# A change to a kernel

A Trainium2 kernel in raw Bass. Each change is traced through the code before it is run; then its result is given, and at the end why.

## The inputs

From the reference program:

~~~python
kernel_name = 'mk_flamingo_gated_d1_seqx_r2_4541a5'
~~~

The reference program's inputs, by name, type and shape:

~~~text
x: float32 [32, 224, 512]
ctx_768: float32 [32, 750, 384]
mask_BxS_bk0: bool [32, 224]
g_xattn: float32 [1]
g_ffn: float32 [1]
L0_xattn_Wq: float32 [512, 512]
L0_xattn_Wkv: float32 [1024, 384]
L0_ffn_w1: float32 [2048, 512]
L0_ffn_b1: float32 [2048]
L0_ffn_w2: float32 [512, 2048]
L0_ffn_b2: float32 [512]
~~~

## The kernel

This version passes the check below. Parts that the changes do not touch are left out, as marked.

~~~python
from contextlib import ExitStack
import concourse.bass as bass
from concourse import mybir
F32, F32R = mybir.dt.float32, mybir.dt.float32r
BF16, F16 = mybir.dt.bfloat16, mybir.dt.float16
I32, U8 = mybir.dt.int32, mybir.dt.uint8
ALU = mybir.AluOpType
ACT = mybir.ActivationFunctionType
AX = mybir.AxisListType
LN_EPS = 1e-5
RMS_EPS = 1e-5
CLIP = 1e-5
# ... lines 13 to 16 left out
def gated_cross_attention_bit_ffn(nc, x, ctx_t, mask_row, mask_col, g_xattn, g_ffn,
                                  wq_t, wkv_t, w1_t, b1, w2_t, b2, out):
    B, S, D = x.shape
    C, M = ctx_t.shape[1], ctx_t.shape[2]
    F = w1_t.shape[1]
    H = 16
# ... lines 23 to 27 left out
    HPG = 128 // HD
    NG = H // HPG
    NP = H // 2
# ... lines 31 to 33 left out
    MJ = 6
    MC = M // MJ
    MH = MJ // 2
# ... lines 37 to 47 left out
    assert 2 * DC == QTR and DC * F == FC * D and QTR % 2 == 0 and HPG == 4 and NG == 4 and CC == 3
# ... lines 49 to 51 left out
    with outer:
        def sem(name):
            return outer.enter_context(nc.semaphore(name))
        def allocator(stack):
            return lambda name, shape, dt=F32: stack.enter_context(nc.sbuf_tensor(name, shape, dt))
# ... lines 57 to 64 left out
        psum = outer.enter_context(nc.psum_tensor("psum", [128, 8, BANK], F32))
# ... lines 66 to 123 left out
        k_h, k_l = sb("k_h", [128, NG, M], F32R), sb("k_l", [128, NG, M], F32R)
# ... lines 125 to 132 left out
        q_h, q_l = sb("q_h", [128, 2, NG, 2, RM], F32R), sb("q_l", [128, 2, NG, 2, RM], F32R)
# ... lines 134 to 138 left out
        o_t = sb("o_t", [128, NG, RM])
# ... lines 140 to 156 left out
        ps_pt = [[psum[0:MC, 2 * e + hf, 0:MH * RP] for hf in range(2)] for e in range(2)]
        ps_proj = [psum[:, 4 + i, :] for i in range(2)]
        ps_xt = psum[:, 4, 0:DC * RP]
        ps_q = psum[:, 5, 0:NG * RP].rearrange("p (g n) -> p g n", g=NG)
        ps_o = psum[:, 6, 0:NG * RM].rearrange("p (g n) -> p g n", g=NG)
        ps_den = psum[0:RM, 6, NG * RP:NG * RP + 2 * NP]
# ... lines 163 to 198 left out
        a_kl, a_va, a_vd = main.kl, main.va, main.vd
        a_wuse, a_wsum, a_wmm, a_wmean = sem("a_wuse"), sem("a_wsum"), sem("a_wmm"), sem("a_wmean")
# ... lines 201 to 206 left out
        class Path:
            def __init__(self, slot):
# ... lines 209 to 215 left out
                self.pt, self.pa, self.pd = sem(f"p{slot}_pt"), sem(f"p{slot}_pa"), sem(f"p{slot}_pd")
                self.o, self.oe = sem(f"p{slot}_o"), sem(f"p{slot}_oe")
                self.rows, self.on = sem(f"p{slot}_rows"), sem(f"p{slot}_on")
            def primed(self):
                return (self.x, self.st, self.mv, self.rstd, self.xn, self.xt, self.xe, self.q, self.qh, self.ql,
                        self.s, self.max, self.exp, self.pt, self.pa, self.pd, self.o, self.oe, self.rows, self.on)
        last, rest = Path(0), Path(1)
        ONE = 1
        primed = (*main.primed(), *last.primed(), a_w, a_wuse, a_wsum, a_wmm, a_wmean, c_st, *aside.primed(), *rest.primed())
# ... lines 225 to 247 left out
        def batches(eng, period, middle, final, first=0, hint=False, peeled=0):
            period(-1, 1, -1, False)
            for b in range(2 * first):
                period(b, b, 0, False)
            with loop(eng, first, B // 4, hint) as t:
                for j in range(2):
                    period(eng.snap(2 * t + j), j, t, False)
            middle()
            for b in range(B // 2, B // 2 + 2 * peeled):
                period(b, b % 2, B // 4, True)
            with loop(eng, B // 4 + peeled, B // 2 - 1, hint) as t:
                for j in range(2):
                    period(eng.snap(2 * t + j), j, t, True)
            period(B - 2, 0, B // 2 - 1, True)
            final()
# ... lines 263 to 339 left out
        with nc.Block() as block:
            @block.sync
            def _(sp):
# ... lines 343 to 362 left out
                def results(b):
                    sp.wait_ge(last.on, b + 1 + ONE)
# ... lines 365 to 406 left out
                def slow(b, n):
# ... lines 408 to 410 left out
                    with sp.Fori(0, NBLK) as k:
# ... lines 412 to 415 left out
                        sp.wait_ge(rest.on, i + 1 + ONE)
# ... lines 417 to 513 left out
                sp.wait_ge(main.k, 2 * NG * B + ONE)
# ... lines 515 to 530 left out
            def _(pool):
# ... lines 532 to 591 left out
                def period(b, j, t, late):
                    ffn = not isinstance(b, int) or b >= 1
                    if j == 0 and more_pairs(t, 1):
                        rstd(last, t + 1)
                    if ffn:
                        for h in range(2):
                            summed(b - 1, h)
                        for h in range(2):
                            centred(b - 1, h)
                    if loads_ahead(b):
                        split_y(b + 2, j)
                    if ffn:
                        for h in range(2):
                            rounded(b - 1, h)
                    if late:
                        weights(b)
                def middle():
                    pool.wait_ge(a_wmean, 4 + ONE)
# ... lines 610 to 637 left out
                def final():
                    weights(B - 1)
                    for h in range(2):
                        summed(B - 2, h)
                    step(1, 1, 0)
# ... lines 643 to 653 left out
                batches(pool, period, middle, final, 1)
                run_steps(pool, step, EARLY, NT + LAG + 1)
            @block.scalar
            def _(act):
# ... lines 658 to 688 left out
                def k_half(m, par, g, hf, f=main):
                    s0, s1 = KH[hf]
                    act.wait_ge(f.k, 2 * NG * m + (2 * g + hf + 1) + ONE)
                    act.activation(k_h[:, g, s0:s1], ps_proj[k_bank[par][g, hf]][:, 0:s1 - s0], ACT.Copy).then_inc(f.kh, 1)
                def v_chunk(m, par, slot, i, f=main):
                    act.wait_ge(f.v, MJ * m + i + 1 + ONE)
                    act.activation(v[:, slot, i, :], ps_proj[v_bank[par][i]][0:MC], ACT.Copy).then_inc(f.va, 1)
# ... lines 696 to 700 left out
                def first_half(p, n1, g, e):
                    act.wait_ge(p.pt, n1 + (2 * (2 * g + e) + 1))
                    act.activation(prob_t[:, g % 2, e, 0:MH, :].rearrange("p j n -> p (j n)"), ps_pt[e][0],
                                   ACT.Copy).then_inc(p.pa, 1)
                def even(b, t):
                    n0, n1, m = b * NP + ONE, b * (2 * NP) + ONE, b + 1
                    softmax(last, n0, 0, 0)
                    v_chunk(m, 0, 1, 0)
# ... lines 709 to 715 left out
                    v_chunk(m, 0, 1, 2)
# ... lines 717 to 729 left out
                    v_chunk(m, 0, 1, 4)
# ... lines 731 to 738 left out
                def odd(b, t, attends, projects):
                    n0, n1, m = b * NP + ONE, b * (2 * NP) + ONE, b + 1
                    if projects:
                        turned(last, t + 1)
                    if attends:
                        softmax(last, n0, 0, 0)
                        softmax(last, n0, 0, 1)
                    if projects:
                        v_chunk(m, 1, 0, 0)
                        k_half(m, 1, 0, 0)
                    if attends:
# ... lines 750 to 753 left out
                    if projects:
                        k_half(m, 1, 0, 1)
                        v_chunk(m, 1, 0, 2)
                    if attends:
                        first_half(last, n1, 1, 0)
                        first_half(last, n1, 1, 1)
                    if projects:
# ... lines 761 to 764 left out
                    if attends:
                        softmax(last, n0, 2, 0)
                    if projects:
                        k_half(m, 1, 1, 1)
                    if attends:
# ... lines 770 to 772 left out
                    if attends:
                        first_half(last, n1, 2, 0)
                        first_half(last, n1, 2, 1)
                    if projects:
                        v_chunk(m, 1, 0, 4)
                    if attends:
                        softmax(last, n0, 3, 0)
                        softmax(last, n0, 3, 1)
                    if projects:
                        k_half(m, 1, 2, 0)
                        heads(last, t + 1)
                    if attends:
                        first_half(last, n1, 3, 0)
                        first_half(last, n1, 3, 1)
                    if projects:
# ... lines 788 to 790 left out
                def period(b, j, t, late):
                    if j == 0:
                        even(b, t)
                    else:
                        odd(b, t, has_part(b), projects_ahead(b))
# ... lines 796 to 829 left out
                def final():
                    b = B - 1
                    n0, n1 = b * NP + ONE, b * (2 * NP) + ONE
                    for g in range(NG - 1):
                        for e in range(2):
                            softmax(last, n0, g, e)
                        for e in range(2):
                            first_half(last, n1, g, e)
                    for e in range(2):
                        softmax(last, n0, NG - 1, e)
                    gelu(0, 0, 0)
                    gelu(0, 0, 1)
                    squares(0, 0)
                    gelu(1, 1, 0)
                    gelu(1, 1, 1)
                    integers(1, 1)
                    squares(1, 1)
                def slow(b, n):
# ... lines 848 to 851 left out
                    v_chunk(n, 0, 0, 0, aside)
                    k_half(n, 0, 0, 0, aside)
                    k_half(n, 0, 0, 1, aside)
                    v_chunk(n, 0, 0, 2, aside)
                    k_half(n, 0, 1, 0, aside)
                    k_half(n, 0, 1, 1, aside)
                    v_chunk(n, 0, 0, 4, aside)
                    for g in range(2, NG):
                        for hf in range(2):
                            k_half(n, 0, g, hf, aside)
                    with act.Fori(0, NBLK) as k:
# ... lines 863 to 866 left out
                        for g in range(NG):
# ... lines 868 to 875 left out
                batches(act, period, lambda: None, final)
                run_steps(act, step, EARLY, NT + LAG)
            @block.vector
            def _(dve):
# ... lines 880 to 903 left out
                    dve.bn_aggr(x_mv[:], x_stats[:]).then_inc(p.mv, 1)
                    dve.sem_clear(own_dve)
                def normalise(p, n, col):
                    at_ = slice(col, col + 1) if isinstance(col, int) else bass.ds(col, 1)
                    dve.wait_ge(p.rstd, n + 1 + ONE)
                    dve.tensor_tensor(x_keep[:], x_rstd[:], mcol[:, at_], ALU.mult).then_inc(own_dve, 1)
                    dve.wait_ge(own_dve, 1)
                    dve.tensor_scalar(p.buf[:], p.buf[:], x_mv[:, 0:1], x_keep[:], ALU.subtract, ALU.mult).then_inc(p.xn, 1)
                    dve.sem_clear(own_dve)
                def heads(p, n):
                    dve.wait_ge(p.qh, 4 * (n + 1) + ONE)
                    for s in range(2):
                        for e in range(2):
                            dve.scalar_tensor_tensor(out=q_l[:, s, :, e, :], in0=ps_q[:, :, RM * s:RM * s + RM],
                                                     scalar=head_col[:, e:e + 1], in1=q_h[:, s, :, e, :].bitcast(F32),
                                                     op0=ALU.mult, op1=ALU.subtract).then_inc(p.ql, 1)
                def negated_max(p, n0, g, e):
                    i = 2 * g + e
                    dve.wait_ge(p.s, n0 + (i + 1))
                    dve.tensor_reduce(nmax[:, i:i + 1], ps_score[e][0:RP], AX.X, ALU.max, negate=True).then_inc(p.max, 1)
                def k_half(m, par, g, hf, f=main):
                    s0, s1 = KH[hf]
                    dve.wait_ge(f.kh, 2 * NG * m + (2 * g + hf + 1) + ONE)
                    dve.tensor_tensor(k_l[:, g, s0:s1], ps_proj[k_bank[par][g, hf]][:, 0:s1 - s0],
                                      k_h[:, g, s0:s1].bitcast(F32), ALU.subtract).then_inc(f.kl, 1)
                def v_chunk(m, par, slot, i, f=main):
                    dve.wait_ge(f.v, MJ * m + i + 1 + ONE)
                    dve.tensor_copy(v[:, slot, i, :], ps_proj[v_bank[par][i]][0:MC]).then_inc(f.vd, 1)
                def second_half(p, n1, g, e):
                    dve.wait_ge(p.pt, n1 + (2 * (2 * g + e) + 2))
                    dve.tensor_copy(prob_t[:, g % 2, e, MH:MJ, :].rearrange("p j n -> p (j n)"), ps_pt[e][1]).then_inc(p.pd, 1)
                def heads_out(p, n, g):
                    dve.wait_ge(p.o, NG * n + g + 1 + ONE)
                    dve.tensor_copy(o_t[:, g, :], ps_o[:, g, :]).then_inc(p.oe, 1)
                def divided(p, n, stored):
                    dve.wait_ge(p.rows, n + 1 + ONE)
                    dve.reciprocal(rden[:], ps_den).then_inc(own_dve, 1)
                    dve.wait_ge(own_dve, 1)
                    dve.tensor_scalar(rden[:], rden[:], gates[0:RM, 0:1], 1.0, ALU.mult, ALU.mult).then_inc(own_dve, 1)
                    dve.wait_ge(own_dve, 2)
                    dve.wait_ge(p.st, stored)
                    dve.tensor_tensor(attn[:].rearrange("p (m e d) -> p m e d", m=NP, e=2),
                                      ps_rows.rearrange("p (m e d) -> p m e d", m=NP, e=2),
                                      rden[:].rearrange("p (e m a) -> p m e a", e=2, a=1).to_broadcast([RM, NP, 2, HD]),
                                      ALU.mult).then_inc(p.on, 1)
                    dve.sem_clear(own_dve)
                def x1_moments(q, h, f=main, w=0):
                    dve.wait_ge(f.x1, 2 * q + h + 1)
                    ffn_moments(dve, h, own_dve, f.mom, w)
                def x1_peak(q, h, f=main, w=0):
                    dve.wait_ge(f.xc, 2 * q + h + 1)
                    ffn_peak(dve, h, f.max, w)
                def weights(b):
                    dve.wait_ge(a_w, 16 * (b + 1) + ONE)
                    dve.tensor_reduce(w_sums[:, bass.ds(b, 1)], w_part[:], AX.X, ALU.add,
                                      apply_absolute_value=True).then_inc(a_wuse, 1)
                moments(last, 0, 32 + ONE)
                dve.wait_ge(a_mask, 32)
                dve.tensor_copy(mcol[:], mcol8[:]).then_inc(a_mcol, 1)
                for c in range(CC):
                    dve.wait_ge(a_yh, c + 1 + ONE)
                    dve.tensor_tensor(y_l[:, 0, c, :], y[:, c, :], y_h[:, 0, c, :].bitcast(F32), ALU.subtract).then_inc(a_yl, 1)
                dve.wait_ge(a_mcol, 1)
                normalise(last, 0, RB)
                for n, i in enumerate((1, 0)):
                    w = slice(D * i, D * i + D)
                    dve.wait_ge(a_whi, n + 1)
                    dve.tensor_tensor(wkv_l[:, :, w], wkv_raw[:, :, w], wkv_h[:, :, w].bitcast(F32), ALU.subtract).then_inc(a_wlo, 1)
                def even(b, t, late):
                    n0, n1, m = b * NP + ONE, b * (2 * NP) + ONE, b + 1
                    ffn = not isinstance(b, int) or b >= 1
                    if more_pairs(t, 1):
                        moments(last, t + 1, 32 * (t + 2) + ONE)
                    negated_max(last, n0, 0, 0)
                    negated_max(last, n0, 0, 1)
                    if more_pairs(t, 1):
                        normalise(last, t + 1, (t + 1) * (2 * NBLK) + RB)
                    second_half(last, n1, 0, 0)
                    k_half(m, 0, 0, 0)
                    second_half(last, n1, 0, 1)
# ... lines 984 to 990 stand in the diff
                    second_half(last, n1, 1, 0)
                    second_half(last, n1, 1, 1)
                    k_half(m, 0, 1, 0)
                    if ffn:
# ... lines 995 to 1000 stand in the diff
                    k_half(m, 0, 1, 1)
                    v_chunk(m, 0, 1, 3)
                    second_half(last, n1, 2, 0)
                    second_half(last, n1, 2, 1)
                    if ffn:
                        for h in range(2):
# ... lines 1007 to 1019 stand in the diff
                def odd(b, t, late, attends, projects):
                    n0, n1, m = b * NP + ONE, b * (2 * NP) + ONE, b + 1
                    if attends:
                        negated_max(last, n0, 0, 0)
                        negated_max(last, n0, 0, 1)
                    if projects:
                        k_half(m, 1, 0, 0)
                    if attends:
                        second_half(last, n1, 0, 0)
                        second_half(last, n1, 0, 1)
                    if projects:
                        v_chunk(m, 1, 0, 1)
# ... lines 1032 to 1038 stand in the diff
                        x1_moments(b - 1, 0)
                        second_half(last, n1, 1, 0)
                        second_half(last, n1, 1, 1)
                    if projects:
                        k_half(m, 1, 1, 0)
                    if attends:
# ... lines 1045 to 1050 stand in the diff
                    if projects:
                        k_half(m, 1, 1, 1)
                        v_chunk(m, 1, 0, 3)
                    if attends:
                        second_half(last, n1, 2, 0)
                        second_half(last, n1, 2, 1)
                        for h in range(2):
# ... lines 1058 to 1064 stand in the diff
                        second_half(last, n1, 3, 0)
                        second_half(last, n1, 3, 1)
                    if projects:
# ... lines 1068 to 1073 stand in the diff
                        k_half(m, 1, 3, 0)
                    if attends:
                        divided(last, b, 32 * b + ONE)
                    if projects:
                        k_half(m, 1, 3, 1)
                def period(b, j, t, late):
                    if j == 0:
                        even(b, t, late)
                    else:
                        odd(b, t, late, has_part(b), projects_ahead(b))
                def middle():
                    dve.tensor_reduce(w_sum[:], w_sums[:, 0:4 * DC].rearrange("p (i c) -> p i c", i=2), AX.X, ALU.add).then_inc(a_wsum, 1)
                    dve.wait_ge(a_wmm, 1 + ONE)
                    dve.tensor_scalar(w_mean[:], ps_w, 1.0 / (F * D), CLIP, ALU.mult, ALU.max).then_inc(a_wmean, 1)
                    dve.wait_ge(a_wmean, 1 + ONE)
                    dve.reciprocal(w_scale[:], w_mean[:]).then_inc(a_wmean, 1)
                    dve.wait_ge(a_wmean, 2 + ONE)
                    for i in range(2):
                        at_ = B // 2 + B // 4 * i
                        dve.tensor_copy(w_cols[:, at_:at_ + B // 4], w_scale[:, i:i + 1].to_broadcast([128, B // 4])).then_inc(a_wmean, 1)
                    dve.wait_ge(a_wmean, 4 + ONE)
                    dve.wait_ge(a_gate, 1)
                    dve.tensor_scalar(gelu_in[:], w_mean[:, 0:1], 1.0 / LEVELS, 1.0, ALU.mult, ALU.mult).then_inc(a_wmean, 1)
                    dve.tensor_scalar(bias_out[:], w_scale[:, 0:1], LEVELS, 1.0, ALU.mult, ALU.mult).then_inc(a_wmean, 1)
                    dve.tensor_scalar(y_out[:], w_mean[:, 1:2], 1.0 / LEVELS, gates[:, 1:2], ALU.mult, ALU.mult).then_inc(a_wmean, 1)
                    dve.wait_ge(a_wmean, 7 + ONE)
                def widened(s, j, u, i):
                    slot, n = ring_at(j, u, 0, RING)
# ... lines 1102 to 1159 left out
                def final():
                    b = B - 1
                    n0, n1 = b * NP + ONE, b * (2 * NP) + ONE
                    negated_max(last, n0, 0, 0)
                    negated_max(last, n0, 0, 1)
                    second_half(last, n1, 0, 0)
                    second_half(last, n1, 0, 1)
                    inputs(0, 0)
                    negated_max(last, n0, 1, 0)
                    negated_max(last, n0, 1, 1)
                    dve.wait_ge(b_bias, 16)
                    dve.tensor_scalar(b1_row[:], b1_row[:], bias_out[:], 1.0, ALU.mult, ALU.mult).then_inc(b_b1, 1)
                    heads_out(last, b, 0)
                    second_half(last, n1, 1, 0)
                    second_half(last, n1, 1, 1)
                    inputs(1, 1)
                    dve.wait_ge(b_b1, 1)
                    widened(0, 0, 0, 0)
                    negated_max(last, n0, 2, 0)
                    negated_max(last, n0, 2, 1)
                    heads_out(last, b, 1)
                    second_half(last, n1, 2, 0)
                    second_half(last, n1, 2, 1)
                    widened(0, 0, 0, 1)
                    negated_max(last, n0, 3, 0)
                    negated_max(last, n0, 3, 1)
                    heads_out(last, b, 2)
                    for e in range(2):
                        second_half(last, n1, 3, e)
                        dve.wait_ge(last.pt, n1 + (2 * (2 * 3 + e) + 1))
                        dve.tensor_copy(prob_t[:, 1, e, 0:MH, :].rearrange("p j n -> p (j n)"), ps_pt[e][0]).then_inc(last.pa, 1)
                    widened(1, 1, 0, 0)
                    inputs(2, 2)
                    heads_out(last, b, 3)
                    peak(0, 0)
                    widened(1, 1, 0, 1)
                    divided(last, b, 32 * b + ONE)
                    columns(1, 1)
                    peak(1, 1)
                def slow(b, n):
                    k_half(n, 0, 0, 0, aside)
                    v_chunk(n, 0, 0, 1, aside)
# ... lines 1202 to 1204 left out
                    v_chunk(n, 0, 0, 3, aside)
                    k_half(n, 0, 2, 0, aside)
                    v_chunk(n, 0, 0, 5, aside)
# ... lines 1208 to 1210 left out
                    with dve.Fori(0, NBLK) as k:
# ... lines 1212 to 1216 left out
                        for g in range(NG):
# ... lines 1218 to 1221 left out
                            heads_out(rest, i, g)
# ... lines 1223 to 1231 left out
                batches(dve, period, middle, final, 1)
                run_steps(dve, step, EARLY, NT + TURN)
            @block.tensor
            def _(pe):
# ... lines 1236 to 1246 left out
                def query(p, m):
                    pe.wait_ge(p.xe, m + 1 + ONE)
                    for g in range(NG):
# ... lines 1250 to 1253 left out
                def scores(p, slot, g):
                    for n, (qs, ks) in enumerate(((q_h, k_h), (q_h, k_l), (q_l, k_h))):
                        for s0, s1 in SEGS:
                            for e in range(2):
                                r = slice(PW * e, PW * e + PW)
                                mm = pe.matmul(ps_score[e][0:RP, s0:s1], qs[r, slot, g, :, :].rearrange("p e r -> p (e r)"),
                                               ks[r, g, s0:s1], start=(n == 0), stop=(n == 2))
                                if n == 2 and s1 == M:
                                    mm.then_inc(p.s, 1)
                def k_half(par, slot, g, hf, chunks=range(CC), f=main):
                    s0, s1 = KH[hf]
                    w = slice(128 * g, 128 * g + 128)
                    out_ = ps_proj[k_bank[par][g, hf]][:, 0:s1 - s0]
                    for c in chunks:
                        for n, (ws, ys) in enumerate(((wkv_h, y_h), (wkv_h, y_l), (wkv_l, y_h))):
                            mm = pe.matmul(out_, ws[:, c, w], ys[:, slot, c, s0:s1],
                                           start=(c == 0 and n == 0), stop=(c == CC - 1 and n == 2))
                    if c == CC - 1:
                        mm.then_inc(f.k, 1)
                def v_chunk(par, slot, i, f=main):
                    mcols = slice(MC * i, MC * i + MC)
                    out_ = ps_proj[v_bank[par][i]][0:MC]
                    for c in range(CC):
                        for n, (ys, ws) in enumerate(((y_h, wkv_h), (y_h, wkv_l), (y_l, wkv_h))):
                            mm = pe.matmul(out_, ys[:, slot, c, mcols], ws[:, c, D:],
                                           start=(c == 0 and n == 0), stop=(c == CC - 1 and n == 2))
                    mm.then_inc(f.v, 1)
                def turn_prob(p, n0, g, e):
                    i = 2 * g + e
                    pe.wait_ge(p.exp, n0 + (i + 1))
                    for hf in range(2):
                        for j in range(MH):
                            jj = MH * hf + j
                            mm = pe.transpose(ps_pt[e][hf][:, RP * j:RP * j + RP], prob[:, e, MC * jj:MC * jj + MC], ident[0:RP, 0:RP])
                        mm.then_inc(p.pt, 1)
                def weighted(p, n0, slot, g):
                    pe.wait_ge(p.pa, n0 + (2 * g + 2))
                    pe.wait_ge(p.pd, n0 + (2 * g + 2))
                    for j in range(MJ):
                        for h in range(HPG):
                            w = 128 * g + HD * h
                            mm = pe.matmul(ps_o[HD * h:HD * h + HD, g, :], v[:, slot, j, w:w + HD],
                                           prob_t[:, g % 2, h // 2, j, RM * (h % 2):RM * (h % 2) + RM],
                                           start=(j == 0), stop=(j == MJ - 1))
                    mm.then_inc(p.o, 1)
                def turn_out(p, n, g):
                    pe.wait_ge(p.oe, NG * n + g + 1 + ONE)
                    pe.sem_inc(met_pe, 1)
                    pe.transpose(ps_rows[:, 128 * g:128 * g + 128], o_t[:, g, :], ident[:])
                def sums(p):
                    for e in range(2):
                        mm = pe.matmul(ps_den[:, NP * e:NP * e + NP], ident[0:RP, RM * e:RM * e + RM], den[:],
                                       start=True, stop=True)
                    mm.then_inc(p.rows, 1)
                def even(b, means):
                    n0, m = b * NP + ONE, b + 1
                    k0 = 2 * NG * m + ONE
                    pe.wait_ge(last.ql, 2 * b + 4 + ONE)
                    pe.wait_ge(a_kl, k0 - (2 * NG - 2))
                    pe.wait_ge(last.pa, n0)
                    pe.wait_ge(last.pd, n0)
                    scores(last, 0, 0)
                    if means:
                        pe.wait_ge(a_wsum, 1 + ONE)
                        pe.matmul(ps_w, ones[:], w_sum[:], start=True, stop=True).then_inc(a_wmm, 1)
                    pe.wait_ge(a_yl, CC * (b + 2) + ONE)
                    pe.wait_ge(a_kl, k0 - 1)
                    v_chunk(0, 1, 0)
                    pe.wait_ge(a_kl, k0)
                    k_half(0, 1, 0, 0)
                    turn_prob(last, n0, 0, 0)
                    turn_prob(last, n0, 0, 1)
                    pe.wait_ge(a_va, MH * m + 1 + ONE)
                    v_chunk(0, 1, 1)
# ... lines 1328 to 1338 stand in the diff
                    v_chunk(0, 1, 2)
                    turn_prob(last, n0, 1, 0)
# ... lines 1341 to 1350 stand in the diff
                    pe.wait_ge(a_kl, k0 + 3)
                    v_chunk(0, 1, 3)
                    turn_prob(last, n0, 2, 0)
# ... lines 1354 to 1364 stand in the diff
                    v_chunk(0, 1, 5)
                    pe.wait_ge(a_kl, k0 + 5)
                    k_half(0, 1, 2, 1)
                    turn_prob(last, n0, 3, 0)
# ... lines 1369 to 1378 stand in the diff
                    pe.sem_inc(a_yfree, 1)
                def odd(b, t, attends, projects):
                    n0, m = b * NP + ONE, b + 1
                    k0 = 2 * NG * m + ONE
                    if attends:
                        pe.wait_ge(a_kl, k0 - (2 * NG - 2))
                        pe.wait_ge(last.pa, n0)
                        pe.wait_ge(last.pd, n0)
                        scores(last, 1, 0)
                        pe.wait_ge(a_kl, k0 - 1)
                    if projects:
                        turn(last, t + 1)
                        pe.wait_ge(a_yl, CC * (b + 2) + ONE)
                        pe.wait_ge(a_kl, k0)
                        pe.wait_ge(a_wlo, 1)
                        v_chunk(1, 0, 0)
                        pe.wait_ge(a_wlo, 2)
                        pe.wait_ge(last.xe, t + 2 + ONE)
                        k_half(1, 0, 0, 0)
                    if attends:
                        pe.wait_ge(a_kl, k0)
                        turn_prob(last, n0, 0, 0)
                        turn_prob(last, n0, 0, 1)
                    if projects:
                        pe.wait_ge(a_va, MH * m + 1 + ONE)
                        v_chunk(1, 0, 1)
                    if attends:
# ... lines 1406 to 1431 stand in the diff
                        k_half(1, 0, 1, 1)
                        pe.wait_ge(a_kl, k0 + 3)
                        v_chunk(1, 0, 3)
                    if attends:
                        turn_prob(last, n0, 2, 0)
                        turn_prob(last, n0, 2, 1)
                    if projects:
# ... lines 1439 to 1449 stand in the diff
                        pe.wait_ge(a_va, MH * m + 3 + ONE)
                        pe.wait_ge(a_wqs, 1)
                        query(last, t + 1)
                    if attends:
                        turn_prob(last, n0, 3, 0)
                        turn_prob(last, n0, 3, 1)
                    if projects:
# ... lines 1457 to 1463 stand in the diff
                        k_half(1, 0, 2, 1)
                        pe.wait_ge(a_vd, MH * m + 3 + ONE)
                        k_half(1, 0, 3, 0)
# ... lines 1467 to 1472 stand in the diff
                        k_half(1, 0, 3, 1, (2,))
                    pe.sem_inc(a_yfree, 1)
                def period(b, j, t, late):
                    if j == 0:
                        even(b, isinstance(b, int) and b == B // 2)
                    else:
                        odd(b, t, has_part(b), projects_ahead(b))
                def low_halves(t, n):
                    return t.bitcast(F16).rearrange("p (n e) -> p n e", e=2)[:, 128 * n:128 * n + 128, 0]
                def widened(s, j, i):
                    if i == 0:
                        pe.wait_ge(t_xe, s + 1)
                    if is_early(s):
                        if s > 0 or i > 0:
                            pe.wait_ge(t_he, 2 * s + i)
                    elif exists(s - 1):
                        pe.wait_ge(t_he, 2 * (s - 1) + i + 1)
                    out_ = ps_h_early if is_early(s) else ps_h[i]
                    for o in range(2):
                        at_ = FU * i + BANK * o
                        for c in range(DC):
                            mm = pe.matmul(out_[:, BANK * o:BANK * o + BANK], xq_t[:, j % 2, 128 * c:128 * c + 128],
                                           w1_q[:, c, at_:at_ + BANK], start=(c == 0), stop=(c == DC - 1))
                    mm.then_inc(t_h, 1)
                def inputs(k, j, u):
                    slot, n = ring_at(j, u, 0, 4)
                    pe.wait_ge(b_xq[slot], 16 * n)
# ... lines 1500 to 1505 left out
                def step(s, j, u):
                    if is_step(s, EARLY):
                        pe.wait_ge(last.pa, NP * B + ONE)
                        pe.wait_ge(last.pd, NP * B + ONE)
# ... lines 1510 to 1522 left out
                    if is_step(s, EARLY):
                        pe.wait_ge(last.on, B + ONE)
# ... lines 1525 to 1536 left out
                def final():
                    b = B - 1
                    n0, k0 = b * NP + ONE, 2 * NG * B + ONE
                    pe.wait_ge(a_kl, k0 - (2 * NG - 2))
                    pe.wait_ge(last.pa, n0)
                    pe.wait_ge(last.pd, n0)
                    scores(last, 1, 0)
                    pe.wait_ge(a_kl, k0)
                    turn_prob(last, n0, 0, 0)
                    turn_prob(last, n0, 0, 1)
                    pe.wait_ge(last.on, b + ONE)
                    inputs(0, 0, 0)
                    pe.wait_ge(last.pa, n0 + 2)
                    pe.wait_ge(last.pd, n0 + 2)
                    scores(last, 1, 1)
                    pe.wait_ge(a_va, MH * B + ONE)
                    pe.wait_ge(a_vd, MH * B + ONE)
                    pe.wait_ge(a_wuse, 3 * (B // 4) + ONE)
                    widened(0, 0, 0)
                    weighted(last, n0, 1, 0)
                    turn_prob(last, n0, 1, 0)
                    turn_prob(last, n0, 1, 1)
                    turn_out(last, b, 0)
                    inputs(1, 1, 0)
                    pe.wait_ge(last.pa, n0 + 4)
                    pe.wait_ge(last.pd, n0 + 4)
                    scores(last, 1, 2)
                    widened(0, 0, 1)
                    pe.wait_ge(t_xe, 2)
                    weighted(last, n0, 1, 1)
                    turn_prob(last, n0, 2, 0)
                    turn_prob(last, n0, 2, 1)
                    turn_out(last, b, 1)
                    pe.wait_ge(last.pa, n0 + 6)
                    pe.wait_ge(last.pd, n0 + 6)
                    scores(last, 1, 3)
                    widened(1, 1, 0)
                    weighted(last, n0, 1, 2)
                    turn_prob(last, n0, 3, 0)
                    turn_prob(last, n0, 3, 1)
                    turn_out(last, b, 2)
                    inputs(2, 2, 0)
                    pe.wait_ge(t_xe, 3)
                    weighted(last, n0, 1, 3)
                    widened(1, 1, 1)
                    turn_out(last, b, 3)
                    sums(last)
                def slow(b, n):
                    k0, v0 = pe.snap(n * (2 * NG) + ONE), pe.snap(n * MH + ONE)
                    pe.wait_ge(aside.yl, CC * (n + 1) + ONE)
                    v_chunk(0, 1, 0, aside)
                    k_half(0, 1, 0, 0, f=aside)
                    pe.wait_ge(aside.va, v0 + 1)
                    v_chunk(0, 1, 1, aside)
                    pe.wait_ge(aside.kl, k0 + 1)
                    k_half(0, 1, 0, 1, f=aside)
                    pe.wait_ge(aside.vd, v0 + 1)
                    v_chunk(0, 1, 2, aside)
                    pe.wait_ge(aside.kl, k0 + 2)
# ... lines 1596 to 1598 left out
                    pe.wait_ge(aside.kl, k0 + 3)
                    v_chunk(0, 1, 3, aside)
                    pe.wait_ge(aside.kl, k0 + 4)
                    v_chunk(0, 1, 4, aside)
# ... lines 1603 to 1605 left out
                    v_chunk(0, 1, 5, aside)
                    pe.wait_ge(aside.kl, k0 + 5)
# ... lines 1608 to 1610 left out
                    pe.wait_ge(aside.kl, k0 + 6)
                    k_half(0, 1, 3, 1, f=aside)
                    pe.sem_inc(aside.yfree, 1)
                    pe.wait_ge(aside.kl, k0 + 2 * NG)
                    pe.wait_ge(aside.va, v0 + MH)
                    pe.wait_ge(aside.vd, v0 + MH)
                    pe.sem_inc(met_pe, 1)
                    with pe.Fori(0, NBLK) as k:
                        i = pe.snap(n * NBLK + k)
                        n0 = pe.snap(i * NP + ONE)
                        turn(rest, i)
                        query(rest, i)
                        pe.wait_ge(rest.ql, 4 * (i + 1) + ONE)
                        for g in range(NG):
                            pe.wait_ge(rest.pa, n0 + 2 * g)
                            pe.wait_ge(rest.pd, n0 + 2 * g)
                            scores(rest, 0, g)
                            for e in range(2):
                                turn_prob(rest, n0, g, e)
                            weighted(rest, n0, 0, g)
                            turn_out(rest, i, g)
                        sums(rest)
                        pe.wait_ge(rest.on, i + 1 + ONE)
                        pe.sem_inc(met_pe, 1)
                def slow_first():
                    pe.wait_ge(a_wlo, 2)
                    pe.wait_ge(a_wqs, 1)
                def slow_finish(n):
                    pe.wait_ge(s_done, 1)
                slow_pe.each(B, slow_first, slow, slow_finish)
# ... lines 1641 to 1649 stand in the diff
           L0_ffn_w1, L0_ffn_b1, L0_ffn_w2, L0_ffn_b2):
    import numpy as np
    import concourse.bacc as bacc
    from concourse.bass_utils import run_bass_kernel_spmd
    mask = np.asarray(mask_BxS_bk0)
    batches, queries = mask.shape
    laid_out = dict(
        x=x, ctx_t=np.transpose(ctx_768, (0, 2, 1)),
        mask_row=mask.reshape(1, -1), mask_col=mask.reshape(batches * 4, queries // 4).T,
        g_xattn=g_xattn, g_ffn=g_ffn, wq_t=np.transpose(L0_xattn_Wq), wkv_t=np.transpose(L0_xattn_Wkv),
        w1_t=np.transpose(L0_ffn_w1), b1=L0_ffn_b1, w2_t=np.transpose(L0_ffn_w2), b2=L0_ffn_b2)
    nc = bacc.Bacc("TRN2", target_bir_lowering=False, num_devices=1)
    arrays, args = {}, []
    for name in _LAUNCH:
        a = np.ascontiguousarray(laid_out[name])
        arrays["in_" + name] = a
        args.append(nc.dram_tensor("in_" + name, a.shape, mybir.dt.from_np(a.dtype), kind="ExternalInput").ap())
    out = nc.dram_tensor("out_rows", x.shape, F32, kind="ExternalOutput").ap()
    gated_cross_attention_bit_ffn(nc, *args, out)
    done = run_bass_kernel_spmd(nc, [arrays], core_ids=[0])
    return done.results[0]["out_rows"]
~~~

## The check

Each version is built for the chip and then run in the instruction-level simulator with its race detector on. The run must end, and the outputs must be finite and agree with the reference within bounds. A version can fail by a data race, a semaphore race, a deadlock, NaN or inf, wrong values, a read of memory that it has not written, or a refusal by the build. The simulator fills memory that was never written with NaN and refuses most reads of bytes that still belong to an earlier tile. The race detector takes semaphore waits and drains, with what follows from them, as order. Queue order serves between TensorE's matmuls and transposes, except in the row-tile case below; on another engine it does not order a compute instruction's write after an earlier compute instruction's read, whatever the distance. It also counts as data races, when nothing orders them, two engines on one PSUM bank and 32-partition quadrant, reads included; two matmuls from different row tiles of one tiling mode into one bank and quadrant; and two Pool instructions in which different Q7 cores both read or both write the same 16 partitions, the cores being counted from each operand's start partition. A wait on an engine's compute instruction covers its earlier compute instructions. Most reads of SBUF or PSUM bytes last written under another tensor's name are refused, padding included.

## Change 1, to the kernel above

~~~diff
--- before.py
+++ after.py
@@ -984,7 +984,6 @@
                     v_chunk(m, 0, 1, 1)
                     negated_max(last, n0, 1, 0)
                     negated_max(last, n0, 1, 1)
-                    heads_out(last, b, 0)
                     k_half(m, 0, 0, 1)
                     if ffn:
                         x1_moments(b - 1, 0)
@@ -995,6 +994,7 @@
                         x1_moments(b - 1, 1)
                     negated_max(last, n0, 2, 0)
                     negated_max(last, n0, 2, 1)
+                    heads_out(last, b, 0)
                     heads_out(last, b, 1)
                     if not late:
                         weights(b)
@@ -1007,13 +1007,13 @@
                             x1_peak(b - 1, h)
                     negated_max(last, n0, 3, 0)
                     negated_max(last, n0, 3, 1)
-                    heads_out(last, b, 2)
                     k_half(m, 0, 2, 0)
                     v_chunk(m, 0, 1, 5)
                     k_half(m, 0, 2, 1)
                     second_half(last, n1, 3, 0)
                     second_half(last, n1, 3, 1)
                     k_half(m, 0, 3, 0)
+                    heads_out(last, b, 2)
                     heads_out(last, b, 3)
                     divided(last, b, 32 * b + ONE)
                     k_half(m, 0, 3, 1)
@@ -1032,7 +1032,6 @@
                     if attends:
                         negated_max(last, n0, 1, 0)
                         negated_max(last, n0, 1, 1)
-                        heads_out(last, b, 0)
                     if projects:
                         k_half(m, 1, 0, 1)
                     if attends:
@@ -1045,6 +1044,7 @@
                         x1_moments(b - 1, 1)
                         negated_max(last, n0, 2, 0)
                         negated_max(last, n0, 2, 1)
+                        heads_out(last, b, 0)
                         heads_out(last, b, 1)
                         if not late:
                             weights(b)
@@ -1058,7 +1058,6 @@
                             x1_peak(b - 1, h)
                         negated_max(last, n0, 3, 0)
                         negated_max(last, n0, 3, 1)
-                        heads_out(last, b, 2)
                     if projects:
                         k_half(m, 1, 2, 0)
                     if attends:
@@ -1068,6 +1067,7 @@
                         heads(last, t + 1)
                         v_chunk(m, 1, 0, 5)
                     if attends:
+                        heads_out(last, b, 2)
                         heads_out(last, b, 3)
                     if projects:
                         k_half(m, 1, 2, 1)
@@ -1328,11 +1328,6 @@
                     pe.wait_ge(last.pa, n0 + 2)
                     pe.wait_ge(last.pd, n0 + 2)
                     scores(last, 0, 1)
-                    pe.wait_ge(last.on, b + ONE)
-                    pe.wait_ge(a_vd, MH * (b + 1) + ONE)
-                    if means:
-                        pe.wait_ge(a_wmean, 1 + ONE)
-                    weighted(last, n0, 0, 0)
                     pe.wait_ge(a_kl, k0 + 1)
                     k_half(0, 1, 0, 1)
                     pe.wait_ge(a_vd, MH * m + 1 + ONE)
@@ -1341,10 +1336,14 @@
                     turn_prob(last, n0, 1, 1)
                     pe.wait_ge(a_kl, k0 + 2)
                     k_half(0, 1, 1, 0)
-                    turn_out(last, b, 0)
                     pe.wait_ge(last.pa, n0 + 4)
                     pe.wait_ge(last.pd, n0 + 4)
                     scores(last, 0, 2)
+                    pe.wait_ge(last.on, b + ONE)
+                    pe.wait_ge(a_vd, MH * (b + 1) + ONE)
+                    if means:
+                        pe.wait_ge(a_wmean, 1 + ONE)
+                    weighted(last, n0, 0, 0)
                     weighted(last, n0, 0, 1)
                     pe.wait_ge(a_va, MH * m + 2 + ONE)
                     k_half(0, 1, 1, 1)
@@ -1354,11 +1353,11 @@
                     turn_prob(last, n0, 2, 1)
                     pe.wait_ge(a_kl, k0 + 4)
                     v_chunk(0, 1, 4)
+                    turn_out(last, b, 0)
                     turn_out(last, b, 1)
                     pe.wait_ge(last.pa, n0 + 6)
                     pe.wait_ge(last.pd, n0 + 6)
                     scores(last, 0, 3)
-                    weighted(last, n0, 0, 2)
                     pe.wait_ge(a_vd, MH * m + 2 + ONE)
                     k_half(0, 1, 2, 0)
                     pe.wait_ge(a_va, MH * m + 3 + ONE)
@@ -1369,10 +1368,11 @@
                     turn_prob(last, n0, 3, 1)
                     pe.wait_ge(a_vd, MH * m + 3 + ONE)
                     k_half(0, 1, 3, 0)
-                    turn_out(last, b, 2)
+                    weighted(last, n0, 0, 2)
                     weighted(last, n0, 0, 3)
                     pe.wait_ge(a_kl, k0 + 6)
                     k_half(0, 1, 3, 1, (0, 1))
+                    turn_out(last, b, 2)
                     turn_out(last, b, 3)
                     sums(last)
                     k_half(0, 1, 3, 1, (2,))
@@ -1406,26 +1406,25 @@
                         pe.wait_ge(last.pa, n0 + 2)
                         pe.wait_ge(last.pd, n0 + 2)
                         scores(last, 1, 1)
+                    if projects:
+                        pe.wait_ge(a_kl, k0 + 1)
+                        k_half(1, 0, 0, 1)
+                        pe.wait_ge(a_vd, MH * m + 1 + ONE)
+                        v_chunk(1, 0, 2)
+                    if attends:
+                        turn_prob(last, n0, 1, 0)
+                        turn_prob(last, n0, 1, 1)
+                    if projects:
+                        pe.wait_ge(a_kl, k0 + 2)
+                        k_half(1, 0, 1, 0)
+                    if attends:
+                        pe.wait_ge(last.pa, n0 + 4)
+                        pe.wait_ge(last.pd, n0 + 4)
+                        scores(last, 1, 2)
                         pe.wait_ge(last.on, b + ONE)
                         pe.wait_ge(a_va, MH * (b + 1) + ONE)
                         pe.wait_ge(a_vd, MH * (b + 1) + ONE)
                         weighted(last, n0, 1, 0)
-                    if projects:
-                        pe.wait_ge(a_kl, k0 + 1)
-                        k_half(1, 0, 0, 1)
-                        pe.wait_ge(a_vd, MH * m + 1 + ONE)
-                        v_chunk(1, 0, 2)
-                    if attends:
-                        turn_prob(last, n0, 1, 0)
-                        turn_prob(last, n0, 1, 1)
-                    if projects:
-                        pe.wait_ge(a_kl, k0 + 2)
-                        k_half(1, 0, 1, 0)
-                    if attends:
-                        turn_out(last, b, 0)
-                        pe.wait_ge(last.pa, n0 + 4)
-                        pe.wait_ge(last.pd, n0 + 4)
-                        scores(last, 1, 2)
                         weighted(last, n0, 1, 1)
                     if projects:
                         pe.wait_ge(a_va, MH * m + 2 + ONE)
@@ -1439,11 +1438,11 @@
                         pe.wait_ge(a_kl, k0 + 4)
                         v_chunk(1, 0, 4)
                     if attends:
+                        turn_out(last, b, 0)
                         turn_out(last, b, 1)
                         pe.wait_ge(last.pa, n0 + 6)
                         pe.wait_ge(last.pd, n0 + 6)
                         scores(last, 1, 3)
-                        weighted(last, n0, 1, 2)
                     if projects:
                         pe.wait_ge(a_vd, MH * m + 2 + ONE)
                         k_half(1, 0, 2, 0)
@@ -1457,7 +1456,7 @@
                         pe.wait_ge(a_kl, k0 + 5)
                         v_chunk(1, 0, 5)
                     if attends:
-                        turn_out(last, b, 2)
+                        weighted(last, n0, 1, 2)
                         weighted(last, n0, 1, 3)
                     if projects:
                         pe.wait_ge(last.ql, 4 * (t + 2) + ONE)
@@ -1467,6 +1466,7 @@
                         pe.wait_ge(a_kl, k0 + 6)
                         k_half(1, 0, 3, 1, (0, 1))
                     if attends:
+                        turn_out(last, b, 2)
                         turn_out(last, b, 3)
                         sums(last)
                     if projects:
@@ -1641,9 +1641,7 @@
                 pe.wait_ge(a_yh, CC + ONE)
                 for i in range(20):
                     pe.transpose(ps_warm, ident[:], ident[:])
-                for b in range(-1, B - 1):
-                    period(b, b % 2, b // 2, b >= B // 2)
-                final()
+                batches(pe, period, lambda: None, final, 0, True, 1)
                 run_steps(pe, step, EARLY, NT + LAG)
 _LAUNCH = ("x", "ctx_t", "mask_row", "mask_col", "g_xattn", "g_ffn", "wq_t", "wkv_t", "w1_t", "b1", "w2_t", "b2")
 def kernel(x, ctx_768, mask_BxS_bk0, g_xattn, g_ffn, L0_xattn_Wq, L0_xattn_Wkv,
~~~

### Trace

1. Hunks in order.
- DVE `even`: `heads_out(last, b, 0)` moves from after `negated_max` g=1 to just before `heads_out(last, b, 1)`. `heads_out(last, b, 2)` moves to just before `heads_out(last, b, 3)`. They touch `ps_o` (PSUM bank 6), `o_t`, `last.o`, `last.oe`.
- DVE `odd`: the same two moves.
- PE `even`: `weighted` g=0 with its waits on `last.on`, `a_vd` and `a_wmean` moves after `scores(last, 0, 2)`, directly before `weighted` g=1. `turn_out` 0 moves next to `turn_out` 1, `weighted` 2 next to `weighted` 3, and `turn_out` 2 next to `turn_out` 3. They touch bank 6, `prob_t`, `ps_rows`.
- PE `odd`: the same moves, with `last.on`, `a_va` and `a_vd`.
- PE driver: the Python loop over b = -1..B-2 plus `final()` becomes `batches(pe, period, lambda: None, final, 0, True, 1)`.

2. DVE and PE queue order, `even`, b=0: can they block each other? PE needs `last.pd` at n0+4 before `scores` 2, and DVE gives it by `second_half` g=1, which precedes the moved `heads_out` 0. DVE then waits in `negated_max` 2 for `scores` 2, issued before `weighted` 0. `weighted` 0 and 1 come with no DVE step needed after `second_half` 1. PE `turn_out` 0 needs `last.oe` = 1 + ONE, and `heads_out` 0 has by then only `weighted` 0 to wait for. `heads_out` 2 comes after DVE `k_half(m, 0, 3, 0)`; PE issues that projection before `weighted` 2. PE's `a_kl` wait at k0+6 is met by the six earlier DVE `k_half` calls. No cycle.

3. `odd`: DVE `k_half(m, 1, 2, 1)` stands after `heads_out` 2 and 3. PE issues `weighted` 2 and 3, waits for `last.ql` (DVE `heads`, earlier than `heads_out` 2), then `k_half(1, 0, 2, 1)`, and later waits `a_kl` k0+6. DVE can serve all of these in its order. No cycle.

4. `prob_t[:, g % 2]` with later `weighted`: does g=2 overwrite half 0 before `weighted` 0 has read it? ACT and DVE copy g=2 only after `last.pt` for g=2, incremented by `turn_prob(last, n0, 2, ...)`, which PE issues after `weighted` 0 and 1. Matmuls complete in program order. For g=3 the same holds with `weighted` 1. `weighted` 2, now after `turn_prob` 3, reads half 0, whose next writer waits for the next batch's `turn_prob` 0. Closed.

5. Bank 6: `ps_o = psum[:, 6, 0:NG * RM]` holds all four g in one bank, over all 128 partitions (`HD * h` with HPG = 4). `weighted` ends with `mm.then_inc(p.o, 1)` per g. `heads_out` is `dve.wait_ge(p.o, NG * n + g + 1 + ONE)` then `dve.tensor_copy(o_t[:, g, :], ps_o[:, g, :])`. What keeps this read away from PE writes of g+1? Before the change, `turn_out(last, b, 0)` stood between `weighted` 0 and `weighted` 1, and its `pe.wait_ge(p.oe, NG * n + g + 1 + ONE)` made PE wait for the read. `turn_out` 2 did that between `weighted` 2 and 3.

6. After the change, b=0 with ONE = 1: `weighted` 0 raises `last.o` to 2. DVE `heads_out` 0 waits for 2 and may read bank 6. PE goes straight to `weighted` 1, whose waits are `last.pa` and `last.pd` at n0+4, already met before `scores` 2. Those come from ACT `first_half` and DVE `second_half` of g=1, both before `heads_out` 0 in their work, so neither orders the read. The other direction: `heads_out` 0 waits only for `last.o` ≥ 2, and the preceding `negated_max` 2 waits for `last.s`, raised before `weighted` 0. Nothing puts the read after `weighted` 1 either.

7. Disjoint columns do not help. The Trainium skill's PSUM page states that two engines on the same bank and quadrant collide even at different addresses, and asks for guarding by bank. The check counts this as a data race. The same holds for `heads_out` 2 against `weighted` 3, and in `odd` for both pairs.

8. Driver: `batches` with first=0, peeled=1 gives period(-1), a loop for 0..B/2-1, peeled B/2 and B/2+1, a loop, B-2, then `final`. The `means` test on `b == B // 2` meets an integer in the peeled trip. The batch set is unchanged. `loop` itself is left out. `final()` keeps `turn_out` 0 before `weighted` 1.

9. Weighing: the unordered pair `weighted` 1 (PE write) and `heads_out` 0 (DVE read) in bank 6 stands on every schedule from batch 0. No deadlock or stale operand comes before it. The forecast is a data race on the PSUM bank.

Verdict before the run: it fails with a data race (chance of passing: 3 in 100).

### Result

The version failed with a data race.

~~~text
PsumBankConflict: PSUM bank conflict (core 0): DVE READ(psum) and the earlier PE WRITE(psum) both use PSUM bank 6, partitions 0-31, and nothing orders them: the earlier instruction is PE instruction #322 and engine DVE is only synchronized with PE instructions through #305.
Prior Instruction I-7297 :  PE Matmult out=[dt.float32@psum_set+3129:[[4096, 32], [1, 57]]] in=[dt.float32@prob_t_set+1824:[[2736, 125], [1, 57]], dt.float32@v_set+2176:[[6144, 125], [1, 32]]] start_tensor_calc=False stop_tensor_calc=False tile_size=(128, 32) tile_position=(0, 0) 
Current Instruction I-4603 : DVE TensorCopy wait:S[p0_o]>=2 out=[dt.float32@o_t_set:[[228, 128], [1, 57]]] in=[dt.float32@psum_set+3072:[[4096, 128], [1, 57]]]  update:S[p0_oe]++1
~~~

## Trying a fix

Step 6 found this: the DVE TensorCopy waiting `S[p0_o]>=2` is `heads_out` 0, and PE's Matmult to bank 6 at 3129, 57 columns past 3072, belongs to `weighted` 1. Each pair's first copy must wait for its second `weighted`, in `even` and `odd`.

~~~diff
--- before.py
+++ after.py
@@ -995,4 +995,5 @@
                     negated_max(last, n0, 2, 0)
                     negated_max(last, n0, 2, 1)
+                    dve.wait_ge(last.o, NG * b + 2 + ONE)
                     heads_out(last, b, 0)
                     heads_out(last, b, 1)
@@ -1014,4 +1015,5 @@
                     second_half(last, n1, 3, 1)
                     k_half(m, 0, 3, 0)
+                    dve.wait_ge(last.o, NG * b + 4 + ONE)
                     heads_out(last, b, 2)
                     heads_out(last, b, 3)
@@ -1045,4 +1047,5 @@
                         negated_max(last, n0, 2, 0)
                         negated_max(last, n0, 2, 1)
+                        dve.wait_ge(last.o, NG * b + 2 + ONE)
                         heads_out(last, b, 0)
                         heads_out(last, b, 1)
@@ -1068,4 +1071,5 @@
                         v_chunk(m, 1, 0, 5)
                     if attends:
+                        dve.wait_ge(last.o, NG * b + 4 + ONE)
                         heads_out(last, b, 2)
                         heads_out(last, b, 3)
~~~

Both copies of a pair now follow both `weighted` calls, and `turn_out` 1 and 3 hold PE's next writes to bank 6 until the copies end. The second copy already waited for the same count directly afterwards, and PE waits for the first copy only in `turn_out` 0 and 2, which now stand after both `weighted` calls of the pair, so no new cycle arises. `final` and `slow` keep their alternating order. The remaining risk is the rolled PE driver, whose `loop` is left out and which ran only as far as batch 0's race. Chance of passing: 87 in 100.

The patched version passed the check.

The pass confirms that the four waits end the race without a deadlock under the rolled PE driver, whose `loop` is left out; the patched version was not run on a chip. It cures the fault and keeps the paired order and the driver. Only the overlap of each pair's first copy with its second `weighted` goes, which the bank forbids. The `heads_out` 2 wait and the `odd` waits were not tested alone.

## Why change 1 failed

The rule, from the check and the Trainium skill's PSUM page: engines on one bank and quadrant must be ordered, even at disjoint columns. Before the change, the `p.oe` waits in `turn_out` 0 and 2 held PE until the first read of each pair was done. A chip would be harmed when the accesses overlap: error 1004 and mostly wrong reads (not run).

The trace in hindsight. The forecast was right. Steps 5 to 7 decided it: they name the removed `p.oe` wait, the pair `weighted` 1 against `heads_out` 0, and why disjoint columns do not help. The pass of the patched version, which keeps the new PE order and the `batches` driver, settles in the simulator the questions of steps 2, 3, 4 and 8 on deadlock, `prob_t` reuse and the loop. Step 8 leaned on `loop`, which is left out, and said so. The second pair, `heads_out` 2 against `weighted` 3, and the `odd` pairs lack an order in the same way by the printed lines; no message names them.

To carry over. When a change places two matmul groups of one PSUM bank and quadrant back to back, check whether a wait that stood between them kept another engine's read of the first group off the bank; disjoint columns do not replace it.
